# A change to a kernel

A Trainium2 kernel in raw Bass. Each change is traced through the code before it is run; then its result is given, and at the end why.

## The inputs

From the reference program:

~~~python
kernel_name = 'mk_conv_seq_d4_conv_nchw64_578b1a'
~~~

The reference program's inputs, by name, type and shape:

~~~text
x: float32 [4, 64, 64, 64]
L0_conv_dwh_w: float32 [64, 1, 3, 1]
L0_conv_dwh_b: float32 [64]
L0_conv_dww_w: float32 [64, 1, 1, 3]
L0_conv_dww_b: float32 [64]
L0_conv_conv_w: float32 [64, 64, 1, 1]
L0_conv_conv_b: float32 [64]
L0_conv_bn_g: float32 [64]
L0_conv_bn_b: float32 [64]
L0_conv_bn_m: float32 [64]
L0_conv_bn_v: float32 [64]
L0_conv_ln_g: float32 [64]
L0_conv_ln_b: float32 [64]
L0_conv_in_proj_w: float32 [256, 64]
L0_conv_convd_w: float32 [128, 1, 4]
L0_conv_convd_b: float32 [128]
L0_conv_x_proj_w: float32 [36, 128]
L0_conv_dt_proj_w: float32 [128, 4]
L0_conv_dt_proj_b: float32 [128]
L0_conv_A_log: float32 [128, 16]
L0_conv_Dp: float32 [128]
L0_conv_out_proj_w: float32 [64, 128]
L1_conv_hd_w: float32 [96, 64]
L1_conv_hm_in_w: float32 [384, 96]
L1_conv_hm_conv_w: float32 [192, 1, 4]
L1_conv_hm_conv_b: float32 [192]
L1_conv_hm_xproj_w: float32 [198, 192]
L1_conv_hm_dproj_w: float32 [192, 6]
L1_conv_hm_dproj_b: float32 [192]
L1_conv_hm_A_log: float32 [192, 96]
L1_conv_hm_D: float32 [192]
L1_conv_hm_out_w: float32 [96, 192]
L1_conv_hu_w: float32 [64, 96]
L1_conv_hn_gamma: float32 [64]
L1_conv_hn_beta: float32 [64]
L1_conv_hn_mean: float32 [64]
L1_conv_hn_var: float32 [64]
L1_conv_wd_w: float32 [96, 64]
L1_conv_wm_in_w: float32 [384, 96]
L1_conv_wm_conv_w: float32 [192, 1, 4]
L1_conv_wm_conv_b: float32 [192]
L1_conv_wm_xproj_w: float32 [198, 192]
L1_conv_wm_dproj_w: float32 [192, 6]
L1_conv_wm_dproj_b: float32 [192]
L1_conv_wm_A_log: float32 [192, 96]
L1_conv_wm_D: float32 [192]
L1_conv_wm_out_w: float32 [96, 192]
L1_conv_wu_w: float32 [64, 96]
L1_conv_wn_gamma: float32 [64]
L1_conv_wn_beta: float32 [64]
L1_conv_wn_mean: float32 [64]
L1_conv_wn_var: float32 [64]
L2_conv_w1: float32 [32, 64, 3, 3]
L2_conv_b1: float32 [32]
L2_conv_w2: float32 [9, 32, 1, 1]
L2_conv_b2: float32 [9]
L3_conv_in_proj_w: float32 [256, 64]
L3_conv_conv_w: float32 [128, 4]
L3_conv_conv_b: float32 [128]
L3_conv_x_proj_w: float32 [36, 128]
L3_conv_dt_proj_w: float32 [128, 4]
L3_conv_dt_proj_b: float32 [128]
L3_conv_A_log: float32 [128, 16]
L3_conv_D: float32 [128]
L3_conv_out_proj_w: float32 [64, 128]
L3_conv_proj_w: float32 [64, 64]
L3_conv_proj_b: float32 [64]
L3_conv_ln_g: float32 [64]
L3_conv_ln_b: float32 [64]
~~~

## The kernel

This version passes the check below. Parts that the changes do not touch are left out, as marked.

~~~python
from contextlib import ExitStack
import numpy as np
import concourse.bass as bass
from concourse import mybir
F32 = mybir.dt.float32
BF16 = mybir.dt.bfloat16
ALU = mybir.AluOpType
ACT = mybir.ActivationFunctionType
AX_X = mybir.AxisListType.X
B, C, H, W = 4, 64, 64, 64
L = H * W
NT = B * L
TOK = 512
# ... lines 14 to 21 left out
D = 128
NS = 16
RANK = 4
DX = 192
NX = 96
# ... lines 27 to 31 left out
TB = 2 * SEQ
# ... lines 33 to 38 left out
def phase_conv_norm(nc, sem, ident_in, w, x, seq_s, hn_s):
    with ExitStack() as ctx:
        def sb(name, shape):
            return ctx.enter_context(nc.sbuf_tensor("a_" + name, shape, F32))
        def ps(name, shape):
            return ctx.enter_context(nc.psum_tensor("a_" + name, shape, F32))
# ... lines 45 to 51 left out
        center = sb("center", [128, 128])
        mean = sb("mean", [128, 128])
        ident = sb("ident", [128, 128])
        scale = sb("scale", [128, 1])
# ... lines 56 to 64 left out
        pc = ps("pc", [128, TOK])
        pm = ps("pm", [128, TOK])
        pv = ps("pv", [128, TOK])
        pb = ps("pb", [128, 512])
        DWH_B, DWW_B, CONV_B, BN_G, BN_B, BN_M, BN_V, LN_G, LN_B, TH, TW = 0, 1, 2, 3, 4, 5, 6, 7, 8, 9, 12
        s_in, s_img = sem("a_loaded"), sem("a_image_loaded")
        s_pad, s_dve = sem("a_padded"), sem("a_dve_step")
        s_bias, s_lnv = sem("a_bias"), sem("a_bn_rsqrt")
        s_conv, s_seq, s_mean, s_sq = sem("a_conv"), sem("a_seq"), sem("a_centered"), sem("a_squares")
        s_var, s_rstd, s_hn, s_out = sem("a_var"), sem("a_rstd"), sem("a_hn"), sem("a_stored")
        s_ln = sem("a_act_step")
        PREP = 12
        with nc.Block() as block:
# ... lines 78 to 112 left out
            def _(dve):
                k = [0]
                def step(ins):
                    k[0] += 1
                    ins.then_inc(s_dve, 1)
# ... lines 118 to 133 left out
                for g in range(2):
# ... lines 135 to 137 left out
                    for n in range(5):
                        last = v.tensor_scalar(tapw[q, n, q], convT[q, :], taps[q, n:n + 1], None, ALU.mult)
# ... lines 140 to 146 left out
                step(v.tensor_tensor(tmp[:, 0:1], tmp[:, 0:1], pb[:, 0:1], ALU.add))
                step(v.tensor_tensor(tmp[:, 0:1], tmp[:, 0:1], scale[:], ALU.mult))
# ... lines 149 to 157 left out
            def _(act):
# ... lines 159 to 163 left out
                a.activation(tmp[:, 1:2], tmp[:, 1:2], ACT.Exp, scale=-0.5).then_inc(s_lnv, 1)
                act.wait_ge(s_dve, PREP)
                with act.Fori(0, HT) as i:
                    act.wait_ge(s_conv, i + 1)
                    act.wait_ge(s_out, i * 96 + 16 * B)
                    a.activation(seq[:], pc[:], ACT.Relu, bias=shift[:], scale=scale[:]).then_inc(s_seq, 1)
# ... lines 170 to 174 left out
                    a.activation(rstd[:], rstd[:], ACT.Exp, scale=-0.5).then_inc(s_rstd, 1)
            @block.tensor
            def _(pe):
                t = nc.tensor
                pe.wait_ge(s_dve, 7)
                t.matmul(pb[:, 0:1], plain[:], sumb[:], start=True, stop=True).then_inc(s_bias, 1)
                pe.wait_ge(s_img, 16 * B)
                with pe.Fori(0, 2) as b2:
                    with pe.Fori(0, TPB) as rb:
# ... lines 184 to 186 left out
                        for n, (dr, dc) in enumerate([(0, 0), (-1, 0), (1, 0), (0, -1), (0, 1)]):
                            mm = t.matmul(pc[:], tapw[:, n, :], xp[:, bass.ds(r + 1 + dr, ROWS), 1 + dc:1 + dc + W],
# ... lines 189 to 191 left out
                        t.matmul(pm[:], center[:], seq[:], start=True, stop=True).then_inc(s_mean, 1)
                        pe.wait_ge(s_sq, i + 1)
                        t.matmul(pv[:], mean[:], sq[:], start=True, stop=True).then_inc(s_var, 1)
def phase_mamba(nc, sem, ident_in, tag, w, u_s, res_s, out_s, reset, final):
    with ExitStack() as ctx:
        def sb(name, shape, dtype=F32):
            return ctx.enter_context(nc.sbuf_tensor(tag + name, shape, dtype))
        def ps(name, shape):
            return ctx.enter_context(nc.psum_tensor(tag + name, shape, F32))
        GV, LAG = 8, 4
        UB = 4
        ident = sb("ident", [128, 128])
        inT = sb("inT", [128, 2 * D])
        cols = sb("cols", [D, 3 + NS])
        CB, DTB, DP, AL = 0, 1, 2, 3
        xpT = sb("xpT", [D, RANK + 2 * NS])
        xpr = sb("xpr", [RANK, D])
        dtT = sb("dtT", [RANK, D])
        outT = sb("outT", [D, C])
        taprow = sb("taprow", [128, 2, D])
        tapw = sb("tapw", [128, 2, D])
        gatew = sb("gatew", [C, D])
        wdt = sb("wdt", [D, D])
        wbc = sb("wbc", [D, 4, 2 * NS])
        sel = sb("sel", [128, 2 * NS, 128], BF16)
        diag_d = sb("diag_d", [D, D])
        amat = sb("amat", [D, NS])
        cbh = sb("cbh", [D, 1])
        keep = sb("keep", [D, TILES])
        eps = sb("eps", [128, 1])
        mark = sb("mark", [1, 8])
        ocols = sb("ocols", [C, 3])
        opw = sb("opw", [C, D])
        pw = sb("pw", [C, C])
        center = sb("center", [C, C])
        mean = sb("mean", [C, 128])
        pjc = sb("pjc", [C, C])
        half = sb("half", [C, 3])
        u = sb("u", [128, 2, SLOT])
        res = sb("res", [C, 2, TOK])
        th = sb("th", [D, TOK])
        tg = sb("tg", [D, TOK])
        v0 = sb("v0", [D, TOK])
        xc = sb("xc", [D, TOK])
        sp = sb("softplus", [D, TOK])
        rest = sb("rest", [128, TOK])
        bc = sb("bc", [128, 2, TOK], BF16)
        gate = sb("gate", [D, 2, TOK])
# ... lines 240 to 246 stand in the diff
        st = sb("st", [D, NS])
        yz = sb("yz", [D, TOK])
        n1 = sb("n1", [C, TOK])
        n2 = sb("n2", [C, TOK])
        n3 = sb("n3", [C, TOK])
# ... lines 252 to 260 stand in the diff
        s_ready, s_done, s_out = sem(tag + "ready"), sem(tag + "tile_done"), sem(tag + "stored")
        s_xz, s_tanh, s_v, s_xc, s_gate = (sem(tag + n) for n in ("in_proj", "tanh", "conv", "xc", "gate"))
        s_rows, s_dtp, s_hi, s_rest, s_mid, s_bc = (sem(tag + n) for n in ("bc_rows", "dt_pre", "bc_high", "bc_rest",
                                                                          "bc_middle", "bc_split"))
        s_act, s_sp, s_dt, s_dx = (sem(tag + n) for n in ("act_step", "softplus", "dt", "dx"))
        s_bb, s_cb, s_a, s_c = (sem(tag + n) for n in ("b_bcast", "c_bcast", "decay", "c_copied"))
        s_b, s_h, s_g, s_y = (sem(tag + n) for n in ("dbx", "states", "c_times_h", "y_added"))
        s_st, s_yz, s_o = (sem(tag + n) for n in ("state_kept", "gated", "out_proj"))
        s_sq, s_var, s_rs, s_pn, s_tn = (sem(tag + n) for n in ("squares", "var", "rstd", "normed", "silu_tanh"))
# ... lines 270 to 276 left out
        with nc.Block() as block:
            @block.sync
            def _(sync):
# ... lines 280 to 285 left out
                if final:
                    loads += [(ocols[:], w["ocols"]), (opw[:], w["opw"]), (pw[:], w["pw"])]
# ... lines 288 to 312 left out
            def _(dve):
                v = nc.vector
                k = [0]
                def step(ins):
                    k[0] += 1
                    ins.then_inc(s_prep, 1)
                    dve.wait_ge(s_prep, k[0])
                v.memset(st[:], 0.0)
                v.memset(keep[:], 1.0)
                v.memset(sel[:], 0.0)
# ... lines 323 to 328 left out
                v.tensor_scalar(gatew[:], inT[0:C, D:2 * D], 0.5, None, ALU.mult)
                step(v.tensor_scalar(taprow[:], taprow[:], 0.5, None, ALU.mult))
                for n in range(2):
                    v.tensor_tensor(tapw[:, n, :], inT[:, 0:D], taprow[:, n, :], ALU.mult)
                v.tensor_scalar(cbh[:], cols[:, CB:CB + 1], 0.5, None, ALU.mult)
                v.tensor_scalar(diag_d[:], ident[:], cols[:, DP:DP + 1], None, ALU.mult)
                for n in range(3):
                    v.tensor_copy(wbc[:, n, :], xpT[:, RANK:RANK + 2 * NS])
                    r = slice(2 * NS * n, 2 * NS * (n + 1))
                    v.tensor_copy(sel[r], ident[r, r].unsqueeze(2).broadcast_to([2 * NS, 2 * NS, 128]))
                dve.wait_ge(s_wps, 1)
                v.tensor_copy(wdt[:], pf[:, 0:D])
                dve.wait_ge(s_aexp, 1)
                step(v.tensor_scalar(amat[:], amat[:], -1.0, None, ALU.mult))
# ... lines 343 to 349 stand in the diff
                    step(v.tensor_copy(outT[:], pb[:, 0, 0:C]))
                for m, (s, n) in enumerate([(s_b, 2), (s_c, 2), (s_h, UB), (s_g, UB), (s_y, GV), (s_out, 16), (s_ready, 1)]):
                    v.memset(mark[:, m:m + 1], 0.0).then_inc(s, n)
# ... lines 353 to 360 left out
                def remainder(T, tp):
                    dve.wait_ge(s_hi, T + 1)
                    v.tensor_tensor(rest[:], pf[:], bc[:, tp], ALU.subtract).then_inc(s_rest, 1)
                def low(T, tp):
                    dve.wait_ge(s_mid, T + 1)
                    v.tensor_tensor(bc[32:64, tp], rest[32:64], bc[32:64, tp], ALU.subtract).then_inc(s_bc, 1)
                def steps(T, tp):
# ... lines 368 to 370 left out
                    v.tensor_tensor(dx[:, tp], dt[:, tp], xc[:], ALU.mult).then_inc(s_dx, 1)
                def gated(T, tp):
                    dve.wait_ge(s_y, (T + 1) * NS + GV)
# ... lines 374 to 381 left out
                def norm(T):
# ... lines 383 to 385 left out
                    v.tensor_scalar(n1[:], n3[:], half[:, 1:2], half[:, 2:3], ALU.mult, ALU.add).then_inc(s_pn, 1)
# ... lines 387 to 390 left out
                    dve.wait_ge(s_out, 16 * T + 16)
                    residual_ready(T, tp)
                    v.tensor_tensor(ot[:], n3[:], res[:, tp], ALU.add).then_inc(s_done, 1)
# ... lines 394 to 406 stand in the diff
                remainder(0, 0)
                low(0, 0)
                steps(0, 0)
                for i, p, before, behind in tiles(dve):
                    dve.wait_ge(s_dx, i + 1)
                    for n in range(NS):
                        product(i, p, n)
# ... lines 414 to 431 left out
                    scan(i, NS - 1)
                    dve.wait_ge(s_h, i * NS + NS + UB)
                    v.tensor_scalar(st[:], hs[:, :, TOK - 1], keep[:, bass.ds(i, 1)], None, ALU.mult).then_inc(s_st, 1)
# ... lines 435 to 444 left out
            def _(act):
                a = nc.scalar
                act.wait_ge(s_w, 16 * NW)
                a.activation(amat[:], cols[:, AL:AL + NS], ACT.Exp).then_inc(s_aexp, 1)
# ... lines 449 to 453 left out
                def high(T, tp):
                    act.wait_ge(s_rows, T + 1)
                    a.activation(bc[:, tp], pf[:], ACT.Copy).then_inc(s_hi, 1)
                def softplus(T, tp):
# ... lines 458 to 461 left out
                    a.activation(sp[:], sp[:], ACT.Exp, scale=-1.0).then_inc(s_act, 1)
                def middle(T, tp):
                    act.wait_ge(s_rest, T + 1)
                    a.activation(bc[0:64, tp], rest[0:64], ACT.Copy).then_inc(s_mid, 1)
# ... lines 466 to 468 left out
                def squares(T, tp):
                    act.wait_ge(s_o, T + 1)
                    a.activation(n1[:], py[0:C, tp], ACT.Identity, bias=half[:, 0:1])
                    a.activation(n2[:], py[0:C, tp], ACT.Square, bias=half[:, 0:1]).then_inc(s_sq, 1)
                def rsqrt(T, tp):
# ... lines 474 to 476 left out
                    a.activation(n2[:], n2[:], ACT.Exp, scale=-0.5).then_inc(s_rs, 1)
# ... lines 478 to 485 left out
                for i, p, before, behind in tiles(act):
                    act.wait_ge(s_dt, i + 1)
                    for n in range(NS):
                        un = i * NS + n
                        act.wait_ge(s_h, un + 1)
# ... lines 491 to 497 stand in the diff
                            tanhs(i + 1)
                        if behind and n == 9:
                            high(i + 1, 1 - p)
# ... lines 501 to 515 left out
            def _(pool):
                g = nc.gpsimd
                for i, p, before, behind in tiles(pool):
                    for n in range(NS):
                        un = i * NS + n
                        pool.wait_ge(s_h, un + 1 + UB)
                        pool.wait_ge(s_c, un + 3)
                        pool.wait_ge(s_y, un + 1)
                        g.tensor_tensor(gv[:, n % GV, :], hs[:, n, :], cv[:, n % UB, :], ALU.mult).then_inc(s_g, 1)
            @block.tensor
            def _(pe):
                t = nc.tensor
                pe.wait_ge(s_w, 16 * NW)
# ... lines 529 to 535 stand in the diff
                pe.wait_ge(s_ready, 1)
                def in_proj(T, tp, first):
                    pe.wait_ge(s_u[tp], T * 16 + (32 if tp == 0 else 16))
                    if not first:
# ... lines 540 to 558 left out
                def add(i, p, n):
                    pe.wait_ge(s_g, i * NS + n + 1 + UB)
                    t.matmul(py[:, p], ident[:], gv[:, n % GV, :], start=False, stop=(n == NS - 1),
                             skip_group_check=True).then_inc(s_y, 1)
                in_proj(0, 0, True)
                gate_proj(0, 0, True)
                x_proj(0)
                dt_proj(0)
                for i, p, before, behind in tiles(pe):
# ... lines 568 to 577 stand in the diff
                            add(i - 1, 1 - p, NS - LAG + n)
                        if n == LAG - 1:
                            t.matmul(py[:, p], diag_d[:], xc[:], start=True, stop=False, skip_group_check=True)
                        if behind and n == 4:
# ... lines 582 to 592 left out
                for n in range(NS - LAG, NS):
# ... lines 594 to 597 left out
def phase_axis(nc, sem, ident_in, tag, w, x_s, pd_s, acc, vertical):
    with ExitStack() as ctx:
        def sb(name, shape, dtype=F32):
            return ctx.enter_context(nc.sbuf_tensor(tag + name, shape, dtype))
        def ps(name, shape):
            return ctx.enter_context(nc.psum_tensor(tag + name, shape, F32))
        ident = sb("ident", [128, 128])
        tri = sb("tri", [128, TB])
# ... lines 606 to 611 left out
        wbc = sb("wbc", [128, JB, 2, 2 * NX])
# ... lines 613 to 616 left out
        decay = sb("decay", [128, JQ, NX, 16], BF16)
# ... lines 618 to 625 left out
        th = sb("th", [128, JB * TB])
        xc = sb("xc", [128, 2, JB, TB])
        gate = sb("gate", [128, 2, JB * TB])
        ab = sb("ab", [128, JB * TB])
# ... lines 630 to 635 stand in the diff
        pieces = sb("pieces", [128, 3, JB * TB], BF16)
        bct = sb("bct", [128, 2, 2 * 2 * NX])
        lt = sb("lt", [128, 2, 2 * JQ, TB], BF16)
        cbuf = sb("cbuf", [128, 2, 16, DX])
        rbuf = sb("rbuf", [128, 2, 16, DX])
        xr = sb("xr", [128, 3, 2 * DX])
        wr = sb("wr", [128, 3, 4, DX])
        sm = sb("sm", [128, 2, 4, DX])
# ... lines 644 to 646 left out
        pe_e = ps("pe_e", [128, 4, 512])
        pz = ps("pz", [128, 2, 512])
        pdx = ps("pdx", [128, 512])
        pf = ps("pf", [128, 512])
        s_w, s_prep, s_wps, s_aexp, s_ac = (sem(tag + n) for n in ("weights", "prep_step", "weight_product", "a_exp", "a_step"))
        s_go, s_xt, s_pd = sem(tag + "prepared"), sem(tag + "input"), sem(tag + "pieces_stored")
        s_lt = [sem(tag + "pieces_loaded0"), sem(tag + "pieces_loaded1")]
        s_ff, s_fe = sem(tag + "front_full"), sem(tag + "front_free")
        s_th, s_tz, s_act, s_ln, s_dt, s_sf, s_sfx = (sem(tag + n) for n in ("sig_x", "sig_z", "act_step", "log", "dt",
                                                                            "prefix", "suffix"))
        s_p1, s_rest, s_p2, s_pc = (sem(tag + n) for n in ("piece1", "piece_rest", "piece2", "piece3"))
# ... lines 658 to 663 stand in the diff
        TERM_A = (0, 1, 2, 0, 1, 2, 0, 1)
        Y_AT, O_AT, X_AT, DT_AT, BC_AT, Z_AT = 2, 3, 4, 5, 6, 7
        Y_SLOTS = {8: (0, 1), 9: (2, 3), 10: (4,), 11: (5,)}
# ... lines 667 to 672 stand in the diff
            yield 0, 0, 0, True, False
            with eng.Fori(0, NT2 // 2 - 1) as m:
                for k in (1, 2):
                    yield m * 2 + k, k % 2, m + 1, False, False
            yield NT2 - 1, 1, 0, False, True
        raw = cbuf[:].rearrange("p a n d -> p (a n d)")
        raw2 = rbuf[:].rearrange("p a n d -> p (a n d)")
        down2 = raw[0:EX, 0:128]
        inT = raw[0:EX, 128:128 + 2 * DX]
        outw2 = raw[0:EX, 512:512 + 2 * DX].rearrange("e (j g d) -> e j g d", j=JB, g=2)
        upT = raw[0:EX, 1024:1024 + C]
        xpr2 = raw[0:RX, 1280:1280 + 2 * DX].rearrange("r (j g d) -> r j g d", j=JB, g=2)
        dtT = raw[0:RX, 1792:1792 + DX]
        xpT = raw[:, 2048:2048 + JB * 2 * NX].rearrange("p (j n) -> p j n", j=JB)
        taps = raw[:, 3072:3072 + 4 * DX].rearrange("p (k j d) -> p k j d", k=4, j=JB)
        am = raw2[:, 0:JQ * NX]
        arest = raw2[:, JQ * NX:2 * JQ * NX]
        asel = raw2[:, 2 * JQ * NX:3 * JQ * NX]
# ... lines 691 to 696 left out
        with nc.Block() as block:
            @block.sync
            def _(sp):
# ... lines 700 to 706 left out
                for i in range(8):
                    ld(am[16 * i:16 * i + 16].rearrange("p (m n) -> p m n", n=NX),
# ... lines 709 to 718 left out
                def place(tile):
                    return (0, 0) if isinstance(tile, int) else (sp.snap(upper(tile, 3)), sp.snap((tile & 7) * NSEQ))
                def load_x(at, half):
                    b2, row = at
                    for g in range(2):
                        q = slice(64 * g, 64 * g + 64)
                        src = x_s[:, g * HT * TOK:(g + 1) * HT * TOK].rearrange("c (b h w) -> c b h w", b=2, w=W)
                        if vertical:
                            src = src[:, bass.ds(b2, 1), :, bass.ds(row, NSEQ)].squeeze(1)
                            dst = xt3[q, HIST:HIST + SEQ, half * NSEQ:(half + 1) * NSEQ]
                        else:
                            src = src[:, bass.ds(b2, 1), bass.ds(row, NSEQ), :].squeeze(1)
                            dst = xt3[q, half * NSEQ:(half + 1) * NSEQ, HIST:HIST + SEQ]
# ... lines 732 to 734 left out
                with sp.Fori(0, NT2 // 8) as m:
                    for k in range(8):
                        F = m * 8 + k
                        made, stored, used = sp.snap(F + 1), sp.snap(F * 96 + 96), sp.snap(F * GRP + GRP)
                        sp.wait_ge(s_pc, made)
                        for g in range(2):
                            for i in range(3):
                                sp.dma_start(pd_s[i, g * DX:(g + 1) * DX, :].rearrange("(j d) t -> d j t", j=JB),
# ... lines 743 to 753 left out
            def _(dve):
                v = nc.vector
                k = [0]
                def step(ins):
                    k[0] += 1
                    ins.then_inc(s_prep, 1)
# ... lines 760 to 768 left out
                v.tensor_copy(ones[:], ident[0:JB, 0:JB].unsqueeze(2).broadcast_to([JB, JB, TB]))
                step(v.tensor_tensor_scan(tri[:], mask[:, 0:TB], ident[:], 0.0, ALU.mult, ALU.add))
# ... lines 771 to 776 left out
                for g in range(2):
                    q = slice(64 * g, 64 * g + 64)
                    v.tensor_copy(wbc[q, :, g, 0:NX], xpT[q, :, 0:NX])
                    v.tensor_scalar(wbc[q, :, g, NX:2 * NX], xpT[q, :, NX:2 * NX], C_SCALE, None, ALU.mult)
                dve.wait_ge(s_wps, 1)
                for g in range(2):
                    q = slice(64 * g, 64 * g + 64)
                    for tap in range(4):
                        v.tensor_tensor(inw[q, :, tap, q], pe_e[q, 0, 0:DX].rearrange("p (j d) -> p j d", j=JB),
                                        taps[q, tap], ALU.mult)
                    last = v.tensor_copy(inz[q, :, q], pe_e[q, 0, DX:2 * DX].rearrange("p (j d) -> p j d", j=JB))
                step(last)
                dve.wait_ge(s_wps, 1 + JB)
                for kk in range(JB):
                    for g in range(2):
                        q = slice(64 * g, 64 * g + 64)
                        v.tensor_copy(wdt[q, kk, :, q], pe_e[q, 1 + kk, 0:DX].rearrange("p (j d) -> p j d", j=JB))
                dve.wait_ge(s_wps, 4 + JB)
                for j in range(JB):
                    for g in range(2):
                        q = slice(64 * g, 64 * g + 64)
                        v.tensor_copy(wo[q, j, q], pz[q, 0, j * 64:j * 64 + 64])
# ... lines 799 to 813 left out
                for d in range(16):
                    last = v.tensor_scalar(decay[:, :, :, d], asel.rearrange("p (m n) -> p m n", n=NX), low4[:, d:d + 1],
                                           None, ALU.mult)
                step(last)
                for m, (s, n) in enumerate([(s_r, 2), (s_wd, 2), (s_add, UN), (s_res, 1), (s_e, 2 * GRP), (s_go, 1)]):
                    v.memset(mark[:, m:m + 1], 0.0).then_inc(s, n)
                def make_xc(F, q):
                    dve.wait_ge(s_th, F + 1)
                    v.tensor_tensor(xc[:, q].rearrange("p j t -> p (j t)"), pf[:, 0:JB * TB], th[:],
                                    ALU.mult).then_inc(s_fe, 1)
# ... lines 824 to 826 left out
                def make_gate(F, q):
                    dve.wait_ge(s_tz, F + 1)
                    v.tensor_tensor(gate[:, q], pf[:, 0:JB * TB], th[:], ALU.mult).then_inc(s_fe, 1)
                def gated(f, q):
                    dve.wait_ge(s_ff, f + 1)
                    v.tensor_tensor(yz[:].rearrange("p j t -> p (j t)"), pf[:, 0:JB * TB], gate[:, q],
                                    ALU.mult).then_inc(s_fe, 1)
# ... lines 834 to 839 stand in the diff
                    if P % 8 == 0:
                        dve.wait_ge(s_c, T * GRP + 3 * ch + 3)
                    for m in range(2):
                        ins = v.scalar_tensor_tensor(
                            xr[:, P % 3, m * DX:(m + 1) * DX], cbuf[:, ch % 2, (n + m) % 16, :],
                            bct[:, par, g * 2 * NX + n + m:g * 2 * NX + n + m + 1], pdx[:, g * DX:(g + 1) * DX],
                            ALU.mult, ALU.mult)
                    ins.then_inc(s_x, 1)
                def weighted(T, par, P):
                    g, n = P // 48, (P % 48) * 2
                    ch, u = P // 8, (P % 48) // 2
                    if P % 8 == 0:
                        dve.wait_ge(s_r, T * GRP + 3 * ch + 5)
                    if P % 2 == 0:
                        held = {0: 0, 1: UN - 2, 2: UN - 1, 3: UN - 1}.get(u, UN + u - 3)
                        if not (isinstance(T, int) and T == 0 and g == 0 and u == 0):
                            dve.wait_ge(s_add, T * 2 * UN + g * UN + held)
                    dve.wait_ge(s_z, T * PAIRS + P + 1)
                    for m in range(2):
                        at = (P % 2) * 2 + m
                        dst = sm[:, g, at, :] if u == 0 else wr[:, u % 3, at, :]
                        ins = v.scalar_tensor_tensor(
                            dst, pz[:, P % 2, m * DX:(m + 1) * DX],
                            bct[:, par, g * 2 * NX + NX + n + m:g * 2 * NX + NX + n + m + 1],
                            rbuf[:, ch % 2, (n + m) % 16, :], ALU.mult, ALU.mult)
                    ins.then_inc(s_wd, 1)
                make_xc(0, 0)
                prefix(0)
                make_gate(0, 0)
                product(0, 0, 0, 3)
                product(0, 0, 1, 3)
                for T, par, half, first, last in bodies(dve):
                    F, q = T + 1, 1 - par
                    base = T * 6
                    for P in range(PAIRS):
                        if P + 2 < PAIRS:
                            product(T, par, P + 2, None)
                        weighted(T, par, P)
                        if P + 2 >= PAIRS and not last:
                            product(F, q, P + 2 - PAIRS, base + BC_AT + 1)
                        if P == 12 and not first:
                            gated(base + Y_AT, q)
                        if not last:
                            if P == 31:
                                make_xc(F, q)
                            if P == 52:
# ... lines 886 to 890 left out
            def _(act):
# ... lines 892 to 896 left out
                a.activation(bsc[:, 3:4], bsc[:, 3:4], ACT.Exp, scale=-0.5).then_inc(s_aexp, 1)
# ... lines 898 to 906 left out
                def parts(f):
                    act.wait_ge(s_ff, f + 1)
                    a.activation(ab[:], pf[:, 0:JB * TB], ACT.Abs).then_inc(s_act, 1)
                    a.activation(rl[:], pf[:, 0:JB * TB], ACT.Relu).then_inc(s_fe, 1)
# ... lines 911 to 915 left out
                def bc_copy(f, q):
                    act.wait_ge(s_ff, f + 1)
                    a.activation(bct[:, q], pf[:, 0:4 * NX], ACT.Copy).then_inc(s_fe, 1)
                def piece1(F):
                    act.wait_ge(s_sfx, F + 1)
                    if not (isinstance(F, int) and F == 0):
                        act.wait_ge(s_pd, F * 96)
                    a.activation(pieces[:, 0], sfx[:], ACT.Copy).then_inc(s_p1, 1)
                def piece2(F):
                    act.wait_ge(s_rest, F + 1)
                    a.activation(pieces[:, 1], rest[:], ACT.Copy).then_inc(s_p2, 1)
                def out(T, f):
                    act.wait_ge(s_ff, f + 1)
                    if vertical:
                        rows = acc[:, bass.ds(1 + upper(T, 5) * (H + 1), H), bass.ds(1 + (T & 31) * 2, 2)]
                        a.activation(rows.rearrange("p h w -> p w h"), pf[:, 0:TB].rearrange("p (w h) -> p w h", h=H),
                                     ACT.Identity, bias=bsc[:, 1:2], scale=bsc[:, 0:1]).then_inc(s_fe, 1)
                    else:
                        act.wait_ge(s_res, T + 1)
                        a.activation(to[:], pf[:, 0:TB], ACT.Identity, bias=bsc[:, 1:2],
                                     scale=bsc[:, 0:1]).then_inc(s_fe, 1)
# ... lines 937 to 947 stand in the diff
                        act.wait_ge(s_wd, T * PAIRS + 8 * ch - 6)
                    a.activation(rbuf[:, ch % 2, :, 64 * j:64 * j + 64].rearrange("p n (b d) -> p b n d", b=2),
                                 pe_e[:, G % 2 * 2:G % 2 * 2 + 2, :].rearrange("p b (n d) -> p b n d", d=32),
                                 ACT.Sigmoid, bias=consts[:, 1:2], scale=-1.0).then_inc(s_r, 1)
# ... lines 952 to 958 left out
                for j in range(2):
                    c_group(0, 0, j, False)
                for j in range(2):
# ... lines 962 to 967 stand in the diff
                    for ch in range(12):
                        if ch == 11:
                            if last:
                                break
                            TT, nx, free = F, 0, True
                        else:
                            TT, nx, free = T, ch + 1, not (first and ch == 0)
                        for j in range(2):
                            c_group(TT, nx, j, free and j == 0)
                        for j in range(2):
                            r_group(TT, nx, j, free and j == 0)
                        if ch == 2 and not first:
                            out(T - 1, base + O_AT)
                        if not last:
                            if ch == 5:
                                parts(base + DT_AT)
                            if ch == 6:
                                bc_copy(base + BC_AT, q)
                            if ch == 7:
# ... lines 987 to 992 stand in the diff
                            if ch == 5:
                                log(F)
                            if ch == 6:
                                sig_z(base + Z_AT)
                            if ch == 7:
# ... lines 998 to 1000 left out
            def _(pool):
                tt = nc.gpsimd.tensor_tensor
                pool.wait_ge(s_go, 1)
                def steps(F):
                    pool.wait_ge(s_ln, F + 1)
                    tt(dt[:], rl[:], ab[:], ALU.subtract).then_inc(s_dt, 1)
                def make_dx(F, q):
                    pool.wait_ge(s_dt, F + 1)
                    if not (isinstance(F, int) and F == 0):
                        pool.wait_ge(s_dxt, F)
                    tt(dx[:].rearrange("p j t -> p (j t)"), dt[:], xc[:, q].rearrange("p j t -> p (j t)"),
                       ALU.mult).then_inc(s_dx, 1)
                def suffix(F):
                    pool.wait_ge(s_sf, F + 1)
                    s3 = sf[:].rearrange("p (s l) -> p s l", l=SEQ)
                    tt(sfx[:].rearrange("p (s l) -> p s l", l=SEQ), s3,
                       s3[:, :, SEQ - 1:SEQ].broadcast_to([128, 2 * JB, SEQ]), ALU.subtract).then_inc(s_sfx, 1)
                def remainder(F):
                    pool.wait_ge(s_p1, F + 1)
                    tt(rest[:], sfx[:], pieces[:, 0], ALU.subtract).then_inc(s_rest, 1)
                def piece3(F):
                    pool.wait_ge(s_p2, F + 1)
                    tt(pieces[:, 2], rest[:], pieces[:, 1], ALU.subtract).then_inc(s_pc, 1)
                def residual(T, f):
                    slot = (T & 7) * 2
                    pool.wait_ge(s_fe, f + 1)
                    to3 = to[:].rearrange("p (s l) -> p s l", l=SEQ)
                    tt(to3, to3, xt3[:, bass.ds(slot, 2), HIST:HIST + SEQ], ALU.add).then_inc(s_r0, 1)
                    pool.wait_ge(s_r0, T + 1)
                    image = acc[:, bass.ds(1 + upper(T, 5) * (H + 1) + (T & 31) * 2, 2), 1:1 + W]
                    tt(image, image, to3, ALU.add).then_inc(s_res, 1)
                def add(T, g, u):
                    pool.wait_ge(s_wd, T * PAIRS + g * 48 + 2 * u + 4)
# ... lines 1034 to 1039 stand in the diff
                    pool.wait_ge(s_tr, T * 2 + g + 1)
                    if not (isinstance(T, int) and T == 0):
                        pool.wait_ge(s_ff, T * 6 + Y_AT + 1)
                    tt(yb[:, :, g, :], sm[:, g, 0].rearrange("p (j d) -> p j d", j=JB),
# ... lines 1044 to 1048 left out
                piece3(0)
                for T, par, half, first, last in bodies(pool):
                    F, q = T + 1, 1 - par
                    for U in range(48):
# ... lines 1053 to 1058 stand in the diff
                            residual(T - 1, T * 6 + O_AT)
                        if not last:
                            if U == 24:
                                steps(F)
                                make_dx(F, q)
                            if U == 26:
                                suffix(F)
                            if U == 29:
                                remainder(F)
                            if U == 31:
# ... lines 1069 to 1072 left out
            def _(pe):
                t = nc.tensor
                pe.wait_ge(s_w, 16 * NW)
                t.matmul(pe_e[:, 0, 0:2 * DX], down2, inT, start=True, stop=True).then_inc(s_wps, 1)
                for kk in range(JB):
                    t.matmul(pe_e[:, 1 + kk, 0:DX], xpr2[:, kk].rearrange("r g d -> r (g d)"), dtT, start=True,
                             stop=True).then_inc(s_wps, 1)
                for j in range(JB):
                    t.matmul(pz[:, 0, j * 64:j * 64 + 64], outw2[:, j].rearrange("e g d -> e (g d)"), upT, start=True,
                             stop=True).then_inc(s_wps, 1)
                pe.wait_ge(s_go, 1)
                def front_bias(f, row):
                    if not (isinstance(f, int) and f == 0):
                        pe.wait_ge(s_fe, f)
# ... lines 1087 to 1107 left out
                def bc_proj(q, f, k):
                    g, kk = k // JB, k % JB
                    if k == 0:
                        pe.wait_ge(s_fe, f)
                    mm = t.matmul(pf[:, g * 2 * NX:(g + 1) * 2 * NX], xc[:, q, kk, :], wbc[:, kk, g, :],
# ... lines 1113 to 1115 left out
                def gate_proj(F, f, j):
                    if j == 0:
                        pe.wait_ge(s_fe, f)
# ... lines 1119 to 1127 left out
                def turn_dx(F, used):
                    pe.wait_ge(s_dx, F + 1)
                    if used is not None:
                        pe.wait_ge(s_x, used)
                    for j in range(JB):
                        mm = t.matmul(pdx[:, 0:2 * DX].rearrange("p (g e) -> p g e", g=2)[:, :, 64 * j:64 * j + 64],
                                      dx[:, j, :], ident[:].rearrange("p (g e) -> p g e", g=2), start=True, stop=True)
                    mm.then_inc(s_dxt, 1)
                def turn_y(T, q, f, k):
                    j = k // 2
                    if k == 0:
                        pe.wait_ge(s_fe, f)
# ... lines 1140 to 1147 left out
                def out_proj(f, j):
                    if j == 0:
                        pe.wait_ge(s_fe, f)
# ... lines 1151 to 1153 left out
                def fill(T, par, ch, j, b):
                    G = 3 * ch + j
                    if b == 0:
                        pe.wait_ge(s_r, T * GRP + G + 1)
                    g, n0 = ch // 6, ch % 6 * 16
                    for h in range(2):
                        m = j * 4 + 2 * b + h
                        dst = pe_e[:, G % 2 * 2 + b, :].rearrange("p (n d) -> p n d", d=32)[:, :, 16 * h:16 * h + 16]
                        mm = t.matmul(dst, lt[:, par, g * JQ + m, :], decay[:, m, n0:n0 + 16, :], start=True, stop=True)
# ... lines 1163 to 1171 stand in the diff
                front_bias(1, 1)
                for k in range(JB * JB):
                    dt_proj(0, k)
                for k in range(2 * JB):
# ... lines 1176 to 1178 left out
                turn_dx(0, None)
                pe.wait_ge(s_lt[0], 128)
                for ch, j in ((0, 0), (0, 1), (0, 2), (1, 0), (1, 1)):
                    for b in range(2):
                        fill(0, 0, ch, j, b)
                sums(0, 0)
                sums(0, 1)
                for T, par, half, first, last in bodies(pe):
                    F, q = T + 1, 1 - par
                    base = T * 6
                    for P in range(PAIRS):
                        ch, at = P // 8, P % 8
                        if P == 84 and not last:
                            pe.wait_ge(s_lt[q], half * 128 + 128)
                        if at in (2, 3) and ch + 1 < 12:
                            fill(T, par, ch + 1, 2, at - 2)
                        elif at in (2, 3) and not last:
                            fill(F, q, 0, 2, at - 2)
                        if at >= 4:
                            j, b = (at - 4) // 2, at % 2
                            if ch + 2 < 12:
                                fill(T, par, ch + 2, j, b)
# ... lines 1201 to 1207 stand in the diff
                            sums(F, P + 2 - PAIRS)
                        if not first:
                            for k in Y_SLOTS.get(P, ()):
                                turn_y(T - 1, q, base + Y_AT, k)
                            if P in (13, 14, 15):
                                out_proj(base + O_AT, P - 13)
                        if not last:
                            if P == 19:
                                front_bias(base + X_AT, 0)
                            for k in X_SLOTS.get(P, ()):
                                in_proj(F, base + X_AT, k)
                            if P == 32:
                                front_bias(base + DT_AT, 1)
                            for k in DT_SLOTS.get(P, ()):
                                dt_proj(q, k)
                            for k in BC_SLOTS.get(P, ()):
                                bc_proj(q, base + BC_AT, k)
                            if P in (51, 52, 53):
                                gate_proj(F, base + Z_AT, P - 51)
# ... lines 1227 to 1230 left out
def phase_filter(nc, sem, ident_in, w, acc, x_s, slots_s):
    with ExitStack() as ctx:
        def sb(name, shape):
            return ctx.enter_context(nc.sbuf_tensor("f_" + name, shape, F32))
        def ps(name, shape):
            return ctx.enter_context(nc.psum_tensor("f_" + name, shape, F32))
# ... lines 1237 to 1244 left out
        sel = sb("sel", [2 * K9, K9, 2, C])
# ... lines 1246 to 1256 left out
        ph = ps("ph", [128, TOK])
        pl = ps("pl", [128, 512])
        pt = ps("pt", [128, TOK])
        pw = ps("pw", [128, 2, TOK])
        s_w, s_prep, s_done, s_out = sem("f_weights"), sem("f_prep_step"), sem("f_tile_done"), sem("f_stored")
        s_h, s_h1, s_h2, s_l, s_d = sem("f_conv1"), sem("f_biased"), sem("f_leaky"), sem("f_logits"), sem("f_dve_step")
        s_lx, s_ex, s_p, s_t, s_wt = sem("f_shifted"), sem("f_exp"), sem("f_softmax"), sem("f_transposed"), sem("f_weights_t")
        s_wb, s_pr, s_sum = sem("f_weight_bcast"), sem("f_product"), sem("f_summed")
        NW = 1 + 2 * 3 + 1
        OUTS = 6
        with nc.Block() as block:
# ... lines 1268 to 1289 left out
            def _(dve):
                v = nc.vector
                k = [0]
                def step(ins):
                    k[0] += 1
                    ins.then_inc(s_prep, 1)
# ... lines 1296 to 1309 left out
                with dve.Fori(0, 2) as b2:
                    with dve.Fori(0, TPB) as rb:
# ... lines 1312 to 1316 left out
                        v.tensor_tensor(lg[:], pl[:, 0:BLK * 2 * K9].rearrange("p (m n) -> p m n", n=K9),
                                        b2r[:].unsqueeze(1).broadcast_to([128, BLK * 2, K9]), ALU.add).then_inc(s_d, 1)
# ... lines 1319 to 1353 left out
            def _(act):
                a = nc.scalar
                act.wait_ge(s_w, 16 * NW)
                with act.Fori(0, HT) as i:
                    act.wait_ge(s_h, i + 1)
                    a.activation(h1[:], ph[0:2 * MID, :], ACT.Identity, bias=b1[:]).then_inc(s_h1, 1)
# ... lines 1360 to 1362 left out
                    a.activation(wt[:], pt[0:2 * K9, :], ACT.Copy).then_inc(s_wt, 1)
            @block.tensor
            def _(pe):
                t = nc.tensor
                def conv(i, r):
# ... lines 1368 to 1373 left out
                    mm.then_inc(s_h, 1)
# ... lines 1375 to 1400 left out
def phase_clear(nc, sem, acc):
    s_clear = sem("acc_cleared")
# ... lines 1403 to 1472 left out
def kernel(**inputs):
# ... lines 1474 to 1476 left out
    arrays, ins = {}, {}
    for name, a in layouts(inputs).items():
        arrays[f"in_{name}"] = a
        ins[name] = nc.dram_tensor(f"in_{name}", a.shape, mybir.dt.from_np(a.dtype), kind="ExternalInput").ap()
# ... lines 1481 to 1485 left out
~~~

## The check

Each version is built for the chip and then run in the instruction-level simulator with its race detector on. The run must end, and the outputs must be finite and agree with the reference within bounds. A version can fail by a data race, a semaphore race, a deadlock, NaN or inf, wrong values, a read of memory that it has not written, or a refusal by the build. The simulator fills memory that was never written with NaN and refuses most reads of bytes that still belong to an earlier tile.

## Change 1, to the kernel above

~~~diff
--- before.py
+++ after.py
@@ -240,7 +240,6 @@
         dt = sb("dt", [D, 2, TOK])
         dx = sb("dx", [D, 2, TOK])
         av = sb("av", [D, UB, TOK])
-        bv = sb("bv", [D, UB, TOK])
         cv = sb("cv", [D, UB, TOK])
         gv = sb("gv", [D, GV, TOK])
         hs = sb("hs", [D, NS, TOK])
@@ -252,9 +251,11 @@
         ot = sb("ot", [C, TOK])
         pf = ps("pf", [128, TOK])
         pg = ps("pg", [128, TOK])
-        pb = ps("pb", [128, 2, TOK])
-        pc = ps("pc", [128, 2, TOK])
+        pb = ps("pb", [128, 3, TOK])
+        pc = ps("pc", [128, TOK])
         py = ps("py", [128, 2, TOK])
+        BANK = (0, 1, 2, 0, 1, 2, 0, 1, 2, 0, 1, 2, 0, 1, 2, 1)
+        FREED = (4, 2, 4) + (3,) * 12 + (2,)
         s_w, s_prep, s_wps, s_aexp = sem(tag + "weights"), sem(tag + "prep_step"), sem(tag + "weights_made"), sem(tag + "a_exp")
         s_u = [sem(tag + "input0"), sem(tag + "input1")]
         s_res = [sem(tag + "residual0"), sem(tag + "residual1")]
@@ -343,7 +344,7 @@
                 if final:
                     v.tensor_tensor(center[:], ident[0:C, 0:C], mean[:, 0:C], ALU.subtract).then_inc(s_wps, 1)
                     dve.wait_ge(s_wps, 3)
-                    v.tensor_copy(half[:, 0:1], pc[0:C, 0, 0:1])
+                    v.tensor_copy(half[:, 0:1], pc[0:C, 0:1])
                     v.tensor_scalar(half[:, 1:3], ocols[:, 1:3], 0.5, None, ALU.mult)
                     v.tensor_copy(pjc[:], pg[0:C, 0:C]).then_inc(s_wps, 1)
                     dve.wait_ge(s_wps, 5)
@@ -394,13 +395,12 @@
                 def product(i, p, n):
                     un = i * NS + n
                     dve.wait_ge(s_bb, un + 1)
-                    dve.wait_ge(s_h, un + 1)
-                    v.tensor_tensor(bv[:, n % UB, :], pb[:, n % 2, :], dx[:, p], ALU.mult).then_inc(s_b, 1)
+                    v.tensor_tensor(pb[:, BANK[n], :], pb[:, BANK[n], :], dx[:, p], ALU.mult).then_inc(s_b, 1)
                 def scan(i, n):
                     un = i * NS + n
                     dve.wait_ge(s_b, un + 3)
                     dve.wait_ge(s_a, un + 1)
-                    v.tensor_tensor_scan(hs[:, n, :], av[:, n % UB, :], bv[:, n % UB, :], st[:, n:n + 1],
+                    v.tensor_tensor_scan(hs[:, n, :], av[:, n % UB, :], pb[:, BANK[n], :], st[:, n:n + 1],
                                          ALU.mult, ALU.add).then_inc(s_h, 1)
                 silu(0)
                 gates(0, 0)
@@ -491,7 +491,7 @@
                         a.activation(av[:, n % UB, :], dt[:, p], ACT.Exp, scale=amat[:, n:n + 1]).then_inc(s_a, 1)
                         act.wait_ge(s_cb, un + 1)
                         act.wait_ge(s_g, un + 1)
-                        a.activation(cv[:, n % UB, :], pc[:, n % 2, :], ACT.Copy).then_inc(s_c, 1)
+                        a.activation(cv[:, n % UB, :], pc[:], ACT.Copy).then_inc(s_c, 1)
                         if before and n == 6 and final:
                             squares(i - 1, 1 - p)
                         if behind and n == 4:
@@ -529,7 +529,7 @@
                 t.matmul(pf[:, 0:D], xpr[:], dtT[:], start=True, stop=True).then_inc(s_wps, 1)
                 if final:
                     pe.wait_ge(s_wps, 2)
-                    t.matmul(pc[0:C, 0, 0:1], center[:], ocols[:, 0:1], start=True, stop=True)
+                    t.matmul(pc[0:C, 0:1], center[:], ocols[:, 0:1], start=True, stop=True)
                     t.matmul(pg[0:C, 0:C], pw[:], center[:], start=True, stop=True).then_inc(s_wps, 1)
                     pe.wait_ge(s_wps, 4)
                     t.matmul(pb[:, 0, 0:C], opw[:], pjc[:], start=True, stop=True).then_inc(s_wps, 1)
@@ -568,10 +568,10 @@
                     pe.wait_ge(s_bc, i + 1)
                     for n in range(NS):
                         un = i * NS + n
-                        pe.wait_ge(s_b, un + 1)
-                        t.matmul(pb[:, n % 2, :], sel[:, n, :], bc[:, p], start=True, stop=True).then_inc(s_bb, 1)
-                        pe.wait_ge(s_c, un + 1)
-                        t.matmul(pc[:, n % 2, :], sel[:, NS + n, :], bc[:, p], start=True, stop=True).then_inc(s_cb, 1)
+                        pe.wait_ge(s_h, un + 1 + UB - FREED[n])
+                        t.matmul(pb[:, BANK[n], :], sel[:, n, :], bc[:, p], start=True, stop=True).then_inc(s_bb, 1)
+                        pe.wait_ge(s_c, un + 2)
+                        t.matmul(pc[:], sel[:, NS + n, :], bc[:, p], start=True, stop=True).then_inc(s_cb, 1)
                         if n >= LAG:
                             add(i, p, n - LAG)
                         elif before:
@@ -630,6 +630,7 @@
         rl = sb("rl", [128, JB * TB])
         dt = sb("dt", [128, JB * TB])
         dx = sb("dx", [128, JB, TB])
+        dxs = sb("dxs", [128, 2, DX])
         sf = sb("sf", [128, JB * TB])
         sfx = sb("sfx", [128, JB * TB])
         rest = sb("rest", [128, JB * TB])
@@ -658,6 +659,7 @@
         s_dx, s_dxt, s_e, s_c, s_r = (sem(tag + n) for n in ("dx", "dx_turned", "exponents", "c_made", "ratio_made"))
         s_x, s_z, s_wd, s_add, s_tr = (sem(tag + n) for n in ("products", "sums", "weighted", "added", "tree"))
         s_r0, s_res = sem(tag + "residual_step"), sem(tag + "residual")
+        s_cb, s_xo, s_dxs = sem(tag + "c_times_b"), sem(tag + "other_products"), sem(tag + "dx_copied")
         PAIRS, GRP, UN = 96, 36, 24
         NT2 = NT // (2 * TB)
         TERM_S = (0, 0, 0, 1, 1, 1, 2, 2)
@@ -667,6 +669,10 @@
         X_SLOTS = {20: (0,), 21: (1,), 22: (2,), 23: (3,), 24: (4, 5), 25: (6, 7), 26: (8,), 27: (9,), 28: (10,), 29: (11,)}
         DT_SLOTS = {33: (0, 1), 34: (2,), 35: (3,), 36: (4,), 37: (5,), 38: (6,), 39: (7,), 40: (8,)}
         BC_SLOTS = {44: (0,), 45: (1,), 46: (2,), 47: (3,), 48: (4, 5)}
+        OTHER = [P for P in range(PAIRS) if P % 8 == 7 or P % 16 == 11]
+        OWN = PAIRS - len(OTHER)
+        def own(P):
+            return sum(1 for k in range(P) if k not in OTHER)
         def upper(i, bits):
             return i >> bits if isinstance(i, int) else (i >> bits).with_bounds(min_val=0, max_val=1)
         def bodies(eng):
@@ -834,6 +840,8 @@
                 def product(T, par, P, bc_done):
                     g, n = P // 48, (P % 48) * 2
                     ch = P // 8
+                    if P in OTHER:
+                        return
                     if P == 0:
                         dve.wait_ge(s_dxt, T + 1)
                         dve.wait_ge(s_fe, bc_done)
@@ -937,11 +945,29 @@
                 def c_group(T, ch, j, free):
                     G = 3 * ch + j
                     if free:
-                        act.wait_ge(s_x, T * PAIRS + 8 * ch - 8)
+                        act.wait_ge(s_z, T * PAIRS + 8 * ch - 8)
                     act.wait_ge(s_e, T * GRP + 2 * GRP + G + 1)
                     a.activation(cbuf[:, ch % 2, :, 64 * j:64 * j + 64].rearrange("p n (b d) -> p b n d", b=2),
                                  pe_e[:, G % 2 * 2:G % 2 * 2 + 2, :].rearrange("p b (n d) -> p b n d", d=32),
                                  ACT.Sigmoid, bias=consts[:, 0:1]).then_inc(s_c, 1)
+                def scale_c(T, q, ch, bc_done):
+                    for P in OTHER:
+                        if P // 8 != ch:
+                            continue
+                        g, n = P // 48, (P % 48) * 2
+                        act.wait_ge(s_c, T * GRP + 3 * ch + 3)
+                        if bc_done is not None:
+                            act.wait_ge(s_fe, bc_done)
+                        for m in range(2):
+                            c = cbuf[:, ch % 2, (n + m) % 16, :]
+                            ins = a.activation(c, c, ACT.Identity,
+                                               scale=bct[:, q, g * 2 * NX + n + m:g * 2 * NX + n + m + 1])
+                        ins.then_inc(s_cb, 1)
+                def dx_copy(F):
+                    act.wait_ge(s_dxt, F + 1)
+                    if not (isinstance(F, int) and F == 0):
+                        act.wait_ge(s_xo, F * len(OTHER))
+                    a.activation(dxs[:].rearrange("p g d -> p (g d)"), pdx[:, 0:2 * DX], ACT.Copy).then_inc(s_dxs, 1)
                 def r_group(T, ch, j, free):
                     G = 3 * ch + j
                     if free:
@@ -962,6 +988,8 @@
                     r_group(0, 0, j, False)
                 c_group(0, 0, 2, False)
                 r_group(0, 0, 2, False)
+                scale_c(0, 0, 0, 3)
+                dx_copy(0)
                 for T, par, half, first, last in bodies(act):
                     F, q = T + 1, 1 - par
                     base = T * 6
@@ -987,6 +1015,11 @@
                                 piece1(F)
                         c_group(TT, nx, 2, False)
                         r_group(TT, nx, 2, False)
+                        if ch == 11:
+                            scale_c(F, q, 0, base + BC_AT + 1)
+                            dx_copy(F)
+                        else:
+                            scale_c(T, par, nx, None)
                         if not last:
                             if ch == 3:
                                 sig_x(base + X_AT)
@@ -1034,6 +1067,13 @@
                     if u > 1:
                         pool.wait_ge(s_add, T * 2 * UN + g * UN + UN + u - 1)
                     tt(sm[:, g], sm[:, g], wr[:, u % 3], ALU.add).then_inc(s_add, 1)
+                def product(T, P):
+                    g, n, ch = P // 48, (P % 48) * 2, P // 8
+                    if P == OTHER[0]:
+                        pool.wait_ge(s_dxs, T + 1)
+                    pool.wait_ge(s_cb, T * len(OTHER) + OTHER.index(P) + 1)
+                    c2 = cbuf[:, ch % 2, n % 16:n % 16 + 2, :]
+                    tt(c2, c2, dxs[:, g:g + 1, :].broadcast_to([128, 2, DX]), ALU.mult).then_inc(s_xo, 1)
                 def tree(T, g):
                     pool.wait_ge(s_add, T * 2 * UN + g * UN + 2 * UN - 1)
                     tt(sm[:, g, 0:2], sm[:, g, 0:2], sm[:, g, 2:4], ALU.add).then_inc(s_tr, 1)
@@ -1053,6 +1093,9 @@
                         g, u = U // UN, U % UN
                         if u > 0:
                             add(T, g, u)
+                        for P in OTHER:
+                            if (P - 7) // 2 == U:
+                                product(T, P)
                         if u == UN - 1:
                             tree(T, g)
                         if U == 10 and not first and not vertical:
@@ -1163,9 +1206,14 @@
                     if b == 1:
                         mm.then_inc(s_e, 1)
                 def sums(T, P):
-                    pe.wait_ge(s_x, T * PAIRS + P + 1)
+                    if P in OTHER:
+                        pe.wait_ge(s_xo, T * len(OTHER) + OTHER.index(P) + 1)
+                        x = cbuf[:, P // 8 % 2, P % 8 * 2:P % 8 * 2 + 2, :].rearrange("p n d -> p (n d)")
+                    else:
+                        pe.wait_ge(s_x, T * OWN + own(P) + 1)
+                        x = xr[:, P % 3, :]
                     pe.wait_ge(s_wd, T * PAIRS + P + 1)
-                    t.matmul(pz[:, P % 2, 0:2 * DX], tri[:], xr[:, P % 3, :], start=True, stop=True).then_inc(s_z, 1)
+                    t.matmul(pz[:, P % 2, 0:2 * DX], tri[:], x, start=True, stop=True).then_inc(s_z, 1)
                 front_bias(0, 0)
                 for k in range(4 * JB):
                     in_proj(0, 0, k)
@@ -1201,7 +1249,7 @@
                             elif not last:
                                 fill(F, q, ch - 10, j, b)
                         if P == 93 and not last:
-                            turn_dx(F, T * PAIRS + PAIRS)
+                            turn_dx(F, T * OWN + OWN)
                         if P + 2 < PAIRS:
                             sums(T, P + 2)
                         elif not last:
~~~

### Trace

1. Hunks in order.
- Mamba SBUF: `bv` is removed.
- Mamba PSUM: `pb` has 3 banks and `pc` has 1; the tables `BANK` and `FREED` are new.
- `half[:, 0:1]` reads `pc[0:C, 0:1]`.
- `product` writes `pb[:, BANK[n]]` in place and loses `wait_ge(s_h, un + 1)`; `scan` reads `pb`.
- ScalarE copies `pc[:]`; the prep matmul writes `pc[0:C, 0:1]`.
- TensorE waits on `s_h` and on `s_c >= un + 2`.
- Axis: new `dxs`, `s_cb`, `s_xo`, `s_dxs`, `OTHER`, `OWN`, `own`.
- The VectorE `product` skips `OTHER`; `c_group` waits on `s_z`.
- New `scale_c` and `dx_copy` on ScalarE, and `product` on GpSimd.
- `sums` reads `cbuf` or `xr`; `turn_dx` waits for `T * OWN + OWN`.

2. Mamba banks. pf 1 + pg 1 + pb 3 + pc 1 + py 2 = 8, as before. The in-place product has one PSUM input (`dx` is in SBUF) and an fp32 PSUM output. The scan has one PSUM tensor input, `pb`; `av` and `st` are in SBUF. The Trainium skill, "PSUM — Partial Sum Buffer", allows VectorE one tensor input from PSUM and 4-byte writes to it. Both operands are legal.

3. Does a matmul overwrite a `pb` bank before its scan ends? `s_h` is preset to 4 and reaches u + 5 when scan u ends. The wait `un + 5 - FREED[n]` therefore means that scan `un - FREED[n]` is done.
- n=0, bank 0: the last user was n=12 of the previous tile, distance 4, FREED 4.
- n=1, bank 1: the last user was n=15, distance 2, FREED 2.
- n=2, bank 2: the last user was n=14, distance 4, FREED 4.
- n=3 to 14: distance 3.
- n=15, bank 1: the last user was n=13, distance 2.

In tile 0 the waits are 1, 4 and 3, all met by the preset. The prep read of `pb[:, 0, 0:C]` is a `step` before `s_ready`. The table matches the banks. `scan` waits for `s_b >= un + 3` with preset 2, which is its own product. The dropped `s_h` wait guarded only `bv`.

4. Cycle? Matmul un=15 needs scan 13. The order of `scan` after `product` lies in left-out lines; the trailing `scan(i, NS - 1)` points to a lag of one. Scan 13 then follows product 14, whose matmul is already issued. For `pc`, `s_c >= un + 2` with preset 2 means copy un−1 is done. That copy needs `s_cb >= un`, g(un−5) and the exp of un−1, which needs scan un−5. All are earlier, so one bank suffices and no cycle forms.

5. `OTHER` holds 7, 15, …, 95 (12 values) and 11, 27, 43, 59, 75, 91 (6 values). That is 18, so OWN = 78. `sums` indexes `P % 8 * 2`; for P=11, n=22 and 22 % 16 = 6 = 3·2, the same rows as `scale_c` and GpSimd. `scale_c` visits `OTHER` in rising order, matching `OTHER.index(P) + 1`. The value is c·bct·dx, as before. `dxs` is written by `dx_copy(0)` before GpSimd passes `s_dxs >= 1`. GpSimd touches SBUF only.

6. Reuse of `cbuf`. `c_group` for chunk ch waits for `s_z >= T*96 + 8ch − 8`, so the sums of all of chunk ch−2 are done. Each of those sums waited on `s_x` or `s_xo`, which covers the VectorE reads and the GpSimd writes. On TensorE, sums(8ch−9) is issued at P = 8ch−11, and the fills it precedes do not depend on that `c_group`. `scale_c` waits for `s_c >= 3ch + 3`, so the three groups have completed.

7. Reuse of `xr`. Product P is issued after `weighted(P−3)`, which waits for `s_z >= P−2`, so sums(P−3) has read slot P % 3. Skipped products change nothing here. `own(P) + 1` counts correctly: P=8 gives 8, from products 0–6 and 8.

8. Cycle through GpSimd? product(P) sits after `add(T, g, u)` at U = (P−7)//2. For P=7, U=0 and there is no add. For P=15, U=4, and add waits for `s_wd >= 12`; with preset 2 that is weighted 0–9, which needs sums(9), long before sums(15). For P=55, U=24 gives u=0. For P=95, U=44, u=20, and the wait of 92 means weighted 89. `scale_c` for chunk 1 follows `r_group(1, 2)`, whose fill is issued at P=2,3. sums(11) comes at P=9. Nothing loops back.

9. `bct` and `dxs` reuse. `scale_c(F, q, 0, base + BC_AT + 1)` waits for the `bc_copy` increment. `bc_copy` into `bct[:, q]` follows the previous tile's `scale_c` reads on the same queue, and its `s_ff` wait chains through `bc_proj` after sums that waited on `s_xo`. `dx_copy(F)` waits for `s_xo >= 18F`, so GpSimd has finished reading `dxs`.

10. Does `turn_dx` overwrite `pdx` before `dx_copy` has read it? `turn_dx(F)` at P=93 waits for `s_x >= T*78 + 78`, which is product 94, issued at P=92. TensorE earlier ran sums(T, 7), which waited on `s_xo`; that needs `s_dxs >= T + 1`. So `dx_copy(T)` was complete, and the write is ordered.

11. Do two engines read `pdx` at once? `pdx` is `[128, 512]` fp32, exactly one bank, on all four quadrants.
- ScalarE: `act.wait_ge(s_dxt, F + 1)`, an `s_xo` wait, then a read of `pdx[:, 0:2 * DX]`.
- VectorE: `dve.wait_ge(s_dxt, T + 1)` at P=0, then `scalar_tensor_tensor` reads of `pdx[:, g * DX:(g + 1) * DX]`.

First tile: `dx_copy(0)` follows `r_group(0, 0, 2)` and `scale_c(0, 0, 0, 3)`. VectorE issues product(0,0) and product(0,1), then product(2), weighted(0), product(3) and so on. Those wait on `s_c >= 3`, `s_r >= 5` and `s_z`. `s_r >= 5` is met by `r_group(0, 0, 2)`, three activations before `dx_copy`. From that moment VectorE streams products 3 to 6 out of `pdx` while ScalarE runs `scale_c` and then `dx_copy`. No VectorE wait names `s_dxs`. `dx_copy` waits on neither `s_x` nor `s_wd`. The first link is sums(0,7), which holds only weighted(7) and what follows. Products 0–6, 8 and 9 are unordered against `dx_copy`, and the same repeats at ch == 11 of every tile.

The Trainium skill, "PSUM — Partial Sum Buffer", states that two engines on one bank × quadrant collide, ScalarE read against VectorE read included, with wrong data for the readers. Before the change only VectorE read `pdx` in the printed lines. This is a PSUM bank conflict that nothing orders.

12. Other new PSUM pairs. `pc` alternates between TensorE and ScalarE through `s_cb` and `s_c`; each `pb` bank alternates between TensorE and VectorE through `s_bb` and `s_h`. Both are closed. `dxs` adds 1536 bytes, and dropping `bv` frees 8 KiB in the mamba phase.

13. Weighing. The counts, slots and write orders all close, and no cycle was found. The one open place is step 11, the unordered ScalarE read in `dx_copy` against the VectorE reads of the `pdx` bank. It is present from the first tile of the axis phase on every schedule. How the detector treats two reads of one bank is not stated in the Trainium skill, which leaves some room for a pass. The forecast is a data race as a PSUM bank conflict on `pdx`.

Verdict before the run: it fails with a data race (chance of passing: 36 in 100).

### Result

The version failed with a data race.

~~~text
PsumBankConflict: PSUM bank conflict (core 0): Activation READ(h_pdx) and the earlier DVE READ(h_pdx) both use PSUM bank 6, partitions 0-31, and nothing orders them: the earlier instruction is DVE instruction #1528 and engine Activation is only synchronized with DVE instructions through #1521.
Prior Instruction I-2893 : DVE TensorScalarPtr out=[dt.float32@h_xr_set+960:[[1152, 128], [1, 192]]] in=[dt.float32@h_cbuf_set+960:[[6144, 128], [1, 192]], dt.float32@h_bct_set+5:[[768, 128], [1, 1]], dt.float32@h_pdx_set:[[512, 128], [1, 192]]] op0=AluOpType.mult reverse0=False op1=AluOpType.mult reverse1=False apply_transpose=False is_tensor_scalar_addr=False is_scalar_tensor_tensor=True is_tensor_tensor_scan=False negate_second_output=False  update:S[h_products]++1
Current Instruction I-5730 : ACT Activation wait:S[h_dx_turned]>=1 out=[dt.float32@h_dxs_set:[[384, 128], [1, 384]]] in=[dt.float32@h_pdx_set:[[512, 128], [1, 384]], 0, 1, 0] func=ActivationFunctionType.Copy  update:S[h_dx_copied]++1
~~~

## Trying a fix

Step 11 found it. The `h_xr` offset 960 and `h_bct` offset 5 identify DVE #1528 as the second half of product(0, 0, 2); Activation's `dx_copy(0)` is synchronized only through #1521. The repair must make each tile's first `pdx` read on VectorE follow `s_dxs`.

~~~diff
--- before.py
+++ after.py
@@ -845,4 +845,5 @@
                     if P == 0:
                         dve.wait_ge(s_dxt, T + 1)
+                        dve.wait_ge(s_dxs, T + 1)
                         dve.wait_ge(s_fe, bc_done)
                     if P % 8 == 0:
~~~

VectorE's reads of `pdx` now follow `dx_copy`; the next `turn_dx` already follows those reads. The risk is a cycle at product(F, 0), issued at P=94. `dx_copy(F)` needs `turn_dx`, released by product 94 at P=92, and GpSimd's product 95, whose add needs weighted 89. Both precede the new wait, and tile 0 needs no VectorE product. A fault in a phase not yet reached remains possible. Chance of passing: 85 in 100.

The patched version passed the check.

The pass confirms that the wait on `s_dxs` closes the reported conflict without a deadlock; the patched version was not run on a chip. It cures the fault. The conflict asks only for an order between the two reads, in either direction, so the try's "must" is too strong. It gives up the overlap of products 0–6 with ScalarE's `scale_c` for chunk 0 and with `dx_copy`. The older wait on `s_dxt` in `product` is now implied, because `dx_copy` waits for it. The other hunks ran only together, so none is proven alone.

## Why change 1 failed

Two engines may not access one PSUM bank × quadrant at the same time, reads included, by the page that step 11 cites, so their accesses need an order. Before the change the printed lines show VectorE as the only reader of `pdx`, with `s_dxt` and `s_x` ordering it against TensorE's writes.

By that page a chip would raise `PSUM_COLLISION` and could return wrong data whenever the two reads overlap in time (not run).

The trace in hindsight. The forecast was right, and step 11 decided it with the real cause.

Step 11 is false in "The first link is sums(0,7)" and "Products 0–6, 8 and 9 are unordered". Product 8 waits for `s_c >= 6`, which `c_group` for chunk 1 raises after `dx_copy(0)` on ScalarE's FIFO queue. The exposed products are 0–6. Its "every tile" also leaves out that the last tile breaks at `ch == 11` and makes no copy.

Step 6 is false in "the fills it precedes do not depend on that `c_group`". The fill of chunk ch with j = 2 comes after sums(8ch−9) and waits, with `s_r` preset to 2, for `r_group(T, ch, 0)`, which follows that `c_group` on ScalarE. No cycle forms there because the fills issued before sums(8ch−9) do not wait for it.

Step 4 inferred the scan lag, whose lines are left out, from the trailing `scan(i, NS - 1)`, and step 9 assumed the left-out `s_ff` increment of `bc_proj`. The result settles step 13's doubt: the detector refuses two engines' unordered reads of one bank. The patched version keeps every line of the change, adds one wait and passes the simulator check.

To carry over. When a change gives a second engine access to a PSUM tensor, check that a semaphore, or a chain of them, orders it against every other engine's access to that bank and quadrant, reads included. Waiting on the same producer does not by itself order two readers with each other.
